# Second read of one half tile of x into a shared scratch buffer, added on GpSimd instead of by an accumulating DMA, with reordered loads, stores and reloads

A Trainium2 kernel in raw Bass, reviewed for correctness before it was run.

## The reference

~~~python
import numpy as np
import jax
import jax.numpy as jnp
def _softmax(x, axis=-1):
    return jax.nn.softmax(x, axis=axis)
def _gelu(x):
    return jax.nn.gelu(x, approximate=True)
def _silu(x):
    return jax.nn.silu(x)
def _sigmoid(x):
    return jax.nn.sigmoid(x)
def _layernorm(x, axis=-1, eps=1e-5):
    m = jnp.mean(x, axis=axis, keepdims=True)
    v = jnp.var(x, axis=axis, keepdims=True)
    return (x - m) / jnp.sqrt(v + eps)
def _scatter_add(tgt, idx, src, axis=0):
    return tgt.at[idx].add(src)
def _segment_sum(src, seg, n):
    return jax.ops.segment_sum(src, seg, n)
kernel_name = 'mk_conv_preact_d1_conv_nchw512_abde29'
def setup_inputs(seed: int = 0):
    np.random.seed(seed)
    _w = jnp.asarray
    def _rec_inputs():
        import jax
        import jax.numpy as jnp
        _gk = jax.random.key(seed)
        x = -8.268e-05 + 0.9999 * jax.random.normal(jax.random.fold_in(_gk, 1), (32, 512, 56, 56), jnp.float32)
        return x
    x = _rec_inputs()
    def _L0_conv_setup():
        import jax, jax.numpy as jnp
        import numpy as np
        B, C, H, W = (32, 512, 56, 56)
        key = jax.random.key(seed)
        k1, k2, k3 = jax.random.split(key, 3)
        x = jax.random.normal(k1, (B, C, H, W), dtype=jnp.float32)
        scale = 1.0 / np.sqrt(C)
        W1 = jax.random.normal(k2, (C, C), dtype=jnp.float32) * scale
        W3 = jax.random.normal(k3, (C, C), dtype=jnp.float32) * scale
        return {'x': x, 'W1': W1, 'W3': W3}
    _L0_conv_all = _L0_conv_setup()
    _L0_conv_in = {k: v for k, v in _L0_conv_all.items() if k in ('W1', 'W3', )}
    del _L0_conv_all
    return {
        "x": x,
        "L0_conv_W1": _L0_conv_in["W1"],
        "L0_conv_W3": _L0_conv_in["W3"],
    }
def reference(x, L0_conv_W1, L0_conv_W3):
    import jax
    import jax.numpy as jnp
    def _L0_conv_ref(x, W1, W3):
        import jax, jax.numpy as jnp
        import numpy as np
        B, C, H, W = (32, 512, 56, 56)
        x = jax.nn.relu(x)
        avg_region = jnp.mean(x, axis=(2, 3), keepdims=True)
        peak_region = jnp.max(x, axis=(2, 3), keepdims=True)
        x = jnp.where(peak_region - avg_region < 0.5, 0.0, x)
        cmax = jnp.max(x, axis=1, keepdims=True)
        cmean = jnp.mean(x, axis=1, keepdims=True)
        bb = 1.0 - jnp.exp(-jnp.abs(cmax - cmean))
        x = bb * x
        x_max = jnp.max(x, axis=(2, 3), keepdims=True)
        pooled = jnp.mean(x, axis=(2, 3))
        control1 = jax.nn.sigmoid(pooled @ W1.T)[:, :, None, None]
        control3 = jax.nn.relu(pooled @ W3.T)
        control3 = jnp.where(control3 < 1.0, 1.2, control3)[:, :, None, None]
        thres = control1 * control3 * x_max
        return jnp.where(x < thres, 0.0, x)
    def _gn(v, G=32, eps=1e-5):
        B_, C_, H_, W_ = v.shape
        g = v.reshape(B_, G, C_ // G, H_, W_)
        m = jnp.mean(g, axis=(2, 3, 4), keepdims=True)
        s = jnp.var(g, axis=(2, 3, 4), keepdims=True)
        return ((g - m) / jnp.sqrt(s + eps)).reshape(v.shape)
    def _ln_c(v, eps=1e-6):
        m = jnp.mean(v, axis=1, keepdims=True)
        s = jnp.var(v, axis=1, keepdims=True)
        return (v - m) / jnp.sqrt(s + eps)
    def _ln_t(v, eps=1e-5):
        m = jnp.mean(v, axis=-1, keepdims=True)
        s = jnp.var(v, axis=-1, keepdims=True)
        return (v - m) / jnp.sqrt(s + eps)
    def _to_tokens(v):
        B_, C_, H_, W_ = v.shape
        return v.reshape(B_, C_, H_ * W_).transpose(0, 2, 1)
    def _from_tokens(t, like):
        B_, C_, H_, W_ = like.shape
        return t.transpose(0, 2, 1).reshape(B_, C_, H_, W_)
    x = x + _L0_conv_ref(_gn(x), L0_conv_W1, L0_conv_W3)
    return x
_drawn_inputs = setup_inputs
def setup_inputs(seed=0):
    import zlib
    import numpy as np
    out = dict(_drawn_inputs(seed))
    spreads = {}
    factors = {'L0_conv_W3': 7.162}
    for name, (base, spread) in spreads.items():
        noise = np.random.default_rng([zlib.crc32(name.encode()), seed]).standard_normal(out[name].shape)
        drawn = base * np.exp(spread * noise) if base else spread * noise
        out[name] = jnp.asarray(drawn.astype(out[name].dtype))
    for name, factor in factors.items():
        out[name] = (out[name] * factor).astype(out[name].dtype)
    return out
~~~

## The kernel before

This version passed the check below.

~~~python
from contextlib import ExitStack
import concourse.bass as bass
from concourse import mybir
F32 = mybir.dt.float32
FP8 = mybir.dt.float8e4
I32 = mybir.dt.int32
ALU = mybir.AluOpType
ACT = mybir.ActivationFunctionType
AX = mybir.AxisListType
P = 128
GROUPS = 32
GN_EPS = 1e-5
PEAK_MARGIN = 0.5
CONTROL_FLOOR = 1.0
CONTROL_DEFAULT = 1.2
SUBSET = 96
XCHUNK = 448
FOLD = 224
MEAN_ROW = 512
XR = 3
IN_PLACE = (0, 1)
KEPT_X = (2, 3)
LOAD_ORDER = (2, 0, 1, 3)
RELU_ORDER = (0, 1, 2, 3)
KEEP_ORDER = (0, 1, 2, 3)
class Steps:
    def __init__(self, eng, sem):
        self.eng, self.sem, self.done = eng, sem, 0
    def step(self, ins):
        self.done += 1
        ins.then_inc(self.sem, 1)
    def wait(self, back=0):
        if self.done > back:
            self.eng.wait_ge(self.sem, self.done - back)
def gated_sparsifier(nc, x, w1, w3, out):
    B, C, H, W = x.shape
    HW = H * W
    T = C // P
    HALF = HW // 2
    PER_GROUP = C // GROUPS
    NBLK = -(-HW // P)
    LAST_W = HW - P * (NBLK - 1)
    NT = -(-NBLK // 2)
    NX = HW // XCHUNK
    NM = -(-HW // MEAN_ROW)
    MEAN_COLS = MEAN_ROW // P
    GROUP_T = (0, 3, 6, 9, NT)
    NG = len(GROUP_T) - 1
    GBLK = [min(2 * t, NBLK) for t in GROUP_T]
    GPIX = [min(P * b, HW) for b in GBLK]
    GMAX = max(GPIX[g + 1] - GPIX[g] for g in range(NG))
    SUMS = ((0, 2), (2, 3), (3, 4))
    NS = len(SUMS)
    PIECES = ((0, HALF // 2), (HALF // 2, HALF), (HALF, HW))
    assert T == 4 and NBLK == 25 and LAST_W == 64 and NX * XCHUNK == HW and NM == 7 and GMAX == 832
    x_tiles = x.rearrange("b (t p) h w -> b p t (h w)", p=P)
    out_tiles = out.rearrange("b (t p) h w -> b p t (h w)", p=P)
    with ExitStack() as ctx:
        def sb(name, shape, dt=F32):
            return ctx.enter_context(nc.sbuf_tensor(name, shape, dt))
        def ps(name, shape):
            return ctx.enter_context(nc.psum_tensor(name, shape, F32))
        def sem(name):
            return ctx.enter_context(nc.semaphore(name))
        xs = sb("xs", [P, XR, T, HW])
        rs = sb("rs", [P, 2, len(KEPT_X), HW])
        wt = sb("wt", [P, 2, T, C])
        junk = sb("junk", [P, HW], FP8)
        rows = sb("rows", [P, C])
        control_sb = rows[:, :]
        mean_rows = rows[:, 0:MEAN_ROW]
        ident = sb("ident", [P, P])
        group_avg = sb("group_avg", [P, P])
        group_pick = sb("group_pick", [P, P])
        group_of = sb("group_of", [P, 8])
        row_group = sb("row_group", [P, 8])
        row_tile = sb("row_tile", [P, T])
        sel = sb("sel", [P, T, 32])
        chan_avg = sb("chan_avg", [P, 63])
        row_pick = sb("row_pick", [P, NM])
        ones = sb("ones", [P, 1])
        half_neg = sb("half_neg", [P, T])
        squares = sb("squares", [P, T + 2])
        row_sum = sb("row_sum", [P, 1])
        row_mean = sb("row_mean", [P, T])
        gst = sb("gst", [P, 2, T])
        gsq = sb("gsq", [P, T])
        gvar = sb("gvar", [P, T])
        geps = sb("geps", [P, T])
        rstd = sb("rstd", [P, T])
        shift = sb("shift", [P, T])
        tile_sum = sb("tile_sum", [P, T])
        warm = sb("warm", [P, 1])
        rsum = sb("rsum", [P, T])
        peak = sb("peak", [P, T])
        margin = sb("margin", [P, T])
        fails = sb("fails", [P, T])
        flag = sb("flag", [1, 1], I32)
        fold = sb("fold", [P, 2, FOLD])
        neg_mean = sb("neg_mean", [P, T])
        fkeep = sb("fkeep", [P, T])
        max_and_mean = sb("max_and_mean", [P, NM * MEAN_COLS, 2])
        diff = sb("diff", [P, NBLK])
        absd = sb("absd", [P, NBLK])
        bb = sb("bb", [P, NBLK])
        ymax_parts = sb("ymax_parts", [P, T, NG])
        ymax = sb("ymax", [P, T])
        pooled = sb("pooled", [P, T, NS])
        logits = sb("logits", [P, 2 * T])
        exp_neg = sb("exp_neg", [P, T])
        den = sb("den", [P, T])
        control1 = sb("control1", [P, T])
        c3_high = sb("c3_high", [P, T])
        c3_low = sb("c3_low", [P, T])
        control3 = sb("control3", [P, T])
        control = sb("control", [P, T])
        thres = sb("thres", [P, T])
        ps_turn = ps("ps_turn", [P, 2, 2, 512])
        ps_gate = ps("ps_gate", [P, 2, 1024])
        small0 = ps_gate[:, 0, GMAX:1024]
        small1 = ps_gate[:, 1, GMAX:1024]
        ps_mean_rows = ps_gate[:, 0, 512:512 + MEAN_ROW]
        ps_count = small0[0:1, P:P + 1]
        ps_group = small1[:, 0:2 * T].rearrange("p (a t) -> p a t", t=T)
        ps_rows_turned = ps_gate[:, 1, 512:512 + C]
        ps_logit_parts = ps_rows_turned.rearrange("p (o k m r) -> p m o k r", o=T, k=2, m=2)[:, :, :, :, 0:NS]
        ps_means = small0[:, P + 4:P + 4 + NM * MEAN_COLS].rearrange("p (i j) -> p i j", j=NM)
        mean_in_place = max_and_mean[:, :, :].rearrange("p (j i) c -> p i j c", i=MEAN_COLS)[:, :, :, 1]
        ps_rowsum = ps_gate[:, 1, 0:XCHUNK]
        ps_control_rows = ps_gate[:, 0, 0:C]
        ps_tile_sums = [ps_turn[:, n // 2, n % 2, 0:XCHUNK] for n in range(T)]
        x_loaded = [[[sem(f"x_loaded_{p}_{t}_{h}") for h in range(2)] for t in range(T)] for p in range(XR)]
        x_stored = [[[sem(f"x_stored_{p}_{t}_{h}") for h in range(2)] for t in range(T)] for p in range(XR)]
        x_added = [[[sem(f"x_added_{p}_{t}_{h}") for h in range(2)] for t in range(len(IN_PLACE))]
                   for p in range(XR)]
        w_loaded = [sem("w1_loaded"), sem("w3_loaded")]
        pool_const = sem("pool_const")
        ident_ready = sem("ident_ready")
        const_step = sem("const_step")
        consts_ready = sem("consts_ready")
        w_turned = sem("w_turned")
        wt_ready = sem("wt_ready")
        act_step = sem("act_step")
        dve_step = sem("dve_step")
        pool_step = sem("pool_step")
        mask_step = sem("mask_step")
        sx_summed = sem("sx_summed")
        first_tile_summed = sem("first_tile_summed")
        first_sum_ready = sem("first_sum_ready")
        first_mean_ready = sem("first_mean_ready")
        first_group_sums = sem("first_group_sums")
        first_group_copied = sem("first_group_copied")
        first_affine_ready = sem("first_affine_ready")
        out_added = [[sem(f"out_added_{t}_{h}") for h in range(2)] for t in range(len(IN_PLACE))]
        x_in_out = [[sem(f"x_in_out_{t}_{h}") for h in range(2)] for t in range(len(IN_PLACE))]
        squared = sem("squared")
        row_mean_ready = sem("row_mean_ready")
        group_sums = sem("group_sums")
        group_copied = sem("group_copied")
        affine_ready = sem("affine_ready")
        relu_done = sem("relu_done")
        fails_ready = sem("fails_ready")
        count_ready = sem("count_ready")
        flag_ready = sem("flag_ready")
        r_final = sem("r_final")
        t_filled = sem("t_filled")
        t_read = sem("t_read")
        mean_rows_mm = sem("mean_rows_mm")
        mean_rows_copied = sem("mean_rows_copied")
        means_mm = sem("means_mm")
        means_ready = sem("means_ready")
        diffed = sem("diffed")
        bb_ready = sem("bb_ready")
        bb_rows = sem("bb_rows")
        gated = sem("gated")
        pooled_ready = sem("pooled_ready")
        control_rows = sem("control_rows")
        control_copied = sem("control_copied")
        logits_mm = sem("logits_mm")
        logits_ready = sem("logits_ready")
        exp_neg_ready = sem("exp_neg_ready")
        kept = sem("kept")
        added = sem("added")
        added_last = sem("added_last")
        def x_tile(s, t):
            return xs[:, s % XR, t, :]
        def r_tile(s, t):
            if t in IN_PLACE:
                return x_tile(s, t)
            return rs[:, s % 2, t - KEPT_X[0], :]
        def half(tile, h):
            return tile[:, HALF * h:HALF * (h + 1)]
        def dram_half(tiles, s, t, h):
            return tiles[s:s + 1, :, t, HALF * h:HALF * (h + 1)].rearrange("b p f -> (b p) f")
        def wait_loaded(eng, s, t):
            for h in range(2):
                eng.wait_ge(x_loaded[s % XR][t][h], 16 * (s // XR + 1))
        def gpix(tile, g, upto=None):
            return tile[:, GPIX[g]:GPIX[g + 1 if upto is None else upto]]
        block = ctx.enter_context(nc.Block())
        @block.sync
        def _(sp):
            def load(s, t, h):
                if s >= XR:
                    sp.wait_ge(x_stored[s % XR][t][h], 16 * (s // XR))
                sp.dma_start(half(x_tile(s, t), h), dram_half(x_tiles, s, t, h)
                             ).then_inc(x_loaded[s % XR][t][h], 16)
            def store(s, t, h):
                if s == B - 1:
                    sp.wait_ge(added_last, 2 * (t - KEPT_X[0]) + h + 1)
                elif t in IN_PLACE:
                    sp.wait_ge(x_added[s % XR][t][h], 16 * (s // XR + 1))
                else:
                    sp.wait_ge(added, 4 * s + 2 * (t - KEPT_X[0]) + h + 1)
                sp.dma_start(dram_half(out_tiles, s, t, h), half(x_tile(s, t), h)
                             ).then_inc(x_stored[s % XR][t][h], 16)
            for t in LOAD_ORDER:
                for h in range(2):
                    load(0, t, h)
            for m, w in enumerate((w1, w3)):
                sp.dma_start(rs[:, 1, m, 0:T * C].rearrange("p (k c) -> p k c", k=T),
                             w.rearrange("(k p) c -> p k c", p=P)).then_inc(w_loaded[m], 16)
            for s in range(1, XR):
                for t in LOAD_ORDER:
                    for h in range(2):
                        load(s, t, h)
            for s in range(B - 1):
                nxt = s + XR
                def reload(t, h):
                    if nxt < B:
                        load(nxt, t, h)
                    elif nxt == B and t in IN_PLACE:
                        sp.dma_start(dram_half(out_tiles, B - 1, t, h), dram_half(x_tiles, B - 1, t, h)
                                     ).then_inc(x_in_out[t][h], 16)
                store(s, 2, 0)
                store(s, 0, 0)
                store(s, 0, 1)
                store(s, 2, 1)
                store(s, 1, 0)
                store(s, 1, 1)
                reload(2, 0)
                store(s, 3, 0)
                reload(0, 0)
                reload(0, 1)
                reload(2, 1)
                store(s, 3, 1)
                reload(1, 0)
                reload(1, 1)
                reload(3, 0)
                reload(3, 1)
            for t in KEPT_X:
                for h in range(2):
                    store(B - 1, t, h)
            for p in range(XR):
                for t in range(T):
                    for h in range(2):
                        if p == (B - 1) % XR and t in IN_PLACE:
                            sp.wait_ge(x_stored[p][t][h], 16 * ((B - 1 - p) // XR))
                            sp.wait_ge(out_added[t][h], 16)
                        else:
                            sp.wait_ge(x_stored[p][t][h], 16 * ((B - 1 - p) // XR + 1))
        @block.tensor
        def _(pe):
            def turn(s, i):
                n = NT * s + i
                if n >= 2:
                    pe.wait_ge(t_read, n - 1)
                for b in range(2 * i, min(2 * i + 2, NBLK)):
                    w = min(P, HW - P * b)
                    for t in range(T):
                        mm = pe.transpose(ps_turn[0:w, n % 2, b - 2 * i, P * t:P * (t + 1)],
                                          r_tile(s, t)[:, P * b:P * b + w], ident[:, :])
                mm.then_inc(t_filled, 1)
            def mean_rows_of(s):
                if s > 0:
                    pe.wait_ge(gated, T * (NG * s - 1))
                for n in range(T * NM):
                    t, j, k = n // NM, n % NM, n % 4
                    w = min(MEAN_ROW, HW - MEAN_ROW * j)
                    mm = pe.matmul(ps_mean_rows[32 * k:32 * k + 32, 0:w], chan_avg[:, 31 - j:63 - j],
                                   r_tile(s, t)[:, MEAN_ROW * j:MEAN_ROW * j + w], start=(n < 4),
                                   stop=(n >= T * NM - 4), skip_group_check=True, tile_position=(0, 32 * k))
                mm.then_inc(mean_rows_mm, 1)
            def turn_means(s):
                pe.wait_ge(mean_rows_copied, s + 1)
                for i in range(MEAN_COLS):
                    mm = pe.matmul(ps_means[:, i, :], mean_rows[:, P * i:P * (i + 1)], row_pick[:, :],
                                   start=True, stop=True)
                mm.then_inc(means_mm, 1)
            def spread(s, g):
                n = NG * s + g
                if n >= 2:
                    pe.wait_ge(gated, T * (n - 1))
                pe.wait_ge(bb_ready, n + 1)
                for b in range(GBLK[g], GBLK[g + 1]):
                    w = min(P, HW - P * b)
                    first = P * (b - GBLK[g])
                    mm = pe.matmul(ps_gate[:, g % 2, first:first + w], bb[0:w, b:b + 1].to_broadcast([w, P]),
                                   ident[0:w, 0:w], start=True, stop=True)
                mm.then_inc(bb_rows, 1)
            def keep_clock(s, n):
                pe.wait_ge(t_read, NT * s + NT - 1)
                for _ in range(n):
                    pe.matmul(ps_turn[:, NT * (s + 1) % 2, 0, :], ident[:, :], wt[:, 0, 0, :], start=True,
                              stop=True, skip_group_check=True)
            def sum_x(s, tiles):
                if s > 1:
                    pe.wait_ge(gated, NG * T * (s - 1))
                for n in tiles:
                    t = LOAD_ORDER[n]
                    wait_loaded(pe, s, t)
                    for c in range(NX):
                        q = NX * n + c
                        k = q % 4
                        mm = pe.matmul(ps_rowsum[32 * k:32 * k + 32, :], sel[:, t, :],
                                       x_tile(s, t)[:, XCHUNK * c:XCHUNK * (c + 1)],
                                       start=(q < 4), stop=(q >= NX * T - 4),
                                       skip_group_check=True, tile_position=(0, 32 * k))
                if n == T - 1:
                    mm.then_inc(sx_summed, 1)
            def first_tile_sum(n):
                t = LOAD_ORDER[n]
                wait_loaded(pe, 0, t)
                for c in range(NX):
                    k = c % 4
                    mm = pe.matmul(ps_tile_sums[n][32 * k:32 * k + 32, :], sel[:, t, :],
                                   x_tile(0, t)[:, XCHUNK * c:XCHUNK * (c + 1)], start=(c < 4), stop=(c >= NX - 4),
                                   skip_group_check=True, tile_position=(0, 32 * k))
                mm.then_inc(first_tile_summed, 1)
            def first_group_stats(n):
                t = LOAD_ORDER[n]
                pe.wait_ge(first_mean_ready, n + 1)
                if n > 0:
                    pe.wait_ge(first_group_copied, n)
                pe.matmul(ps_group[:, 0, t:t + 1], group_pick[:, :], row_mean[:, t:t + 1], start=True, stop=True)
                pe.wait_ge(squared, n + 3)
                mm = pe.matmul(ps_group[:, 1, t:t + 1], group_avg[:, :], squares[:, t:t + 1], start=True,
                               stop=(n > 0), skip_group_check=True)
                if n == 0:
                    for part in range(2):
                        mm = pe.matmul(ps_group[:, 1, t:t + 1], group_avg[:, :], squares[:, T + part:T + part + 1],
                                       start=False, stop=(part == 1), skip_group_check=True)
                mm.then_inc(first_group_sums, 1)
            def group_stats(s):
                pe.wait_ge(row_mean_ready, s)
                if s > 1:
                    pe.wait_ge(logits_ready, s - 1)
                pe.matmul(ps_group[:, 0, :], group_pick[:, :], row_mean[:, :], start=True, stop=True)
                pe.wait_ge(squared, (T + 2) * (s + 1))
                first = LOAD_ORDER[0]
                pe.matmul(ps_group[:, 1, :], group_avg[:, :], squares[:, 0:T], start=True, stop=False,
                          skip_group_check=True)
                for part in range(2):
                    mm = pe.matmul(ps_group[:, 1, first:first + 1], group_avg[:, :],
                                   squares[:, T + part:T + part + 1], start=False, stop=(part == 1),
                                   skip_group_check=True)
                mm.then_inc(group_sums, 1)
            def count_fails(s):
                pe.wait_ge(fails_ready, s + 1)
                for t in range(T):
                    mm = pe.matmul(ps_count, fails[:, t:t + 1], ones[:, :], start=(t == 0), stop=(t == T - 1))
                mm.then_inc(count_ready, 1)
            def control_products(s, products):
                for k in products:
                    pe.wait_ge(pooled_ready, NS * T * s + T * (NS - 1) + k + 1)
                    for m in range(2):
                        first = 32 * (m + 2 * (k % 2))
                        mm = pe.matmul(ps_control_rows[first:first + NS, :], pooled[:, k, :], wt[:, m, k, :],
                                       start=(k < 2), stop=(k >= T - 2), skip_group_check=True,
                                       tile_position=(0, first))
                if k == T - 1:
                    mm.then_inc(control_rows, 1)
            def control_logits(s):
                pe.wait_ge(control_copied, s + 1)
                for o in range(T):
                    mm = pe.transpose(ps_rows_turned[:, P * o:P * (o + 1)], control_sb[:, P * o:P * (o + 1)],
                                      ident[:, :])
                mm.then_inc(logits_mm, 1)
            pe.wait_ge(consts_ready, 1)
            pe.wait_ge(ident_ready, 1)
            first_tile_sum(0)
            for n in range(1, T):
                first_tile_sum(n)
                first_group_stats(n - 1)
            first_group_stats(T - 1)
            for m in range(2):
                pe.wait_ge(w_loaded[m], 16)
                for k in range(T):
                    n = T * m + k
                    if n < 4:
                        pe.wait_ge(first_sum_ready, n + 1)
                    else:
                        pe.wait_ge(wt_ready, n - 3)
                    for c in range(T):
                        mm = pe.transpose(ps_turn[:, n // 2 % 2, n % 2, P * c:P * (c + 1)],
                                          rs[:, 1, m, C * c + P * k:C * c + P * (k + 1)], ident[:, :])
                    mm.then_inc(w_turned, 1)
            pe.wait_ge(wt_ready, 2 * T)
            count_fails(0)
            for s in range(B):
                pe.wait_ge(r_final, s + 1)
                turn(s, 0)
                turn(s, 1)
                if s > 0:
                    control_products(s - 1, range(T))
                turn(s, 2)
                if s > 0:
                    control_logits(s - 1)
                mean_rows_of(s)
                if s + 1 < B:
                    sum_x(s + 1, range(0, 2))
                turn_means(s)
                if s + 1 < B:
                    sum_x(s + 1, range(2, T))
                turn(s, 3)
                if s + 1 < B:
                    group_stats(s + 1)
                turn(s, 4)
                turn(s, 5)
                turn(s, 6)
                spread(s, 0)
                turn(s, 7)
                turn(s, 8)
                spread(s, 1)
                turn(s, 9)
                turn(s, 10)
                turn(s, 11)
                turn(s, 12)
                spread(s, 2)
                keep_clock(s, 3)
                spread(s, 3)
                if s + 1 < B:
                    count_fails(s + 1)
                    keep_clock(s, 2)
                else:
                    keep_clock(s, 6)
            control_products(B - 1, range(T))
            control_logits(B - 1)
        @block.scalar
        def _(act):
            steps = Steps(act, act_step)
            junk_step = Steps(act, squared)
            def square(s, t, cols, part):
                junk_step.wait()
                junk_step.step(act.activation(junk[:, cols], x_tile(s, t)[:, cols], ACT.Square,
                                              scale=float(HW) ** -0.5, accum_out=squares[:, part:part + 1],
                                              saturate=False))
            def square_piece(s, part):
                t = LOAD_ORDER[0]
                act.wait_ge(x_loaded[s % XR][t][part // 2], 16 * (s // XR + 1))
                square(s, t, slice(*PIECES[part]), T + part if part < 2 else t)
            def square_tile(s, n):
                t = LOAD_ORDER[n]
                wait_loaded(act, s, t)
                square(s, t, slice(0, HW), t)
            def row_means(s):
                act.wait_ge(sx_summed, s)
                junk_step.wait()
                steps.step(act.activation(junk[:, 0:XCHUNK], ps_rowsum, ACT.Identity,
                                          scale=-1.0 / (PER_GROUP * HW), accum_out=row_sum[:, :],
                                          saturate=False))
                steps.wait()
                act.activation(row_mean[:, :], row_tile[:, :], ACT.Identity, scale=row_sum[:, :]
                               ).then_inc(row_mean_ready, 1)
            def copy_group(s):
                act.wait_ge(group_sums, s)
                act.activation(gst[:, :, :], ps_group, ACT.Identity).then_inc(group_copied, 1)
            def relu(s, t):
                if s == 0:
                    act.wait_ge(first_affine_ready, LOAD_ORDER.index(t) + 1)
                else:
                    act.wait_ge(affine_ready, s)
                if t in KEPT_X and s == 1:
                    act.wait_ge(w_turned, 2 * T)
                if t in KEPT_X and s >= 2:
                    act.wait_ge(added, 4 * (s - 2) + 2 * (t - KEPT_X[0]) + 2)
                act.activation(r_tile(s, t), x_tile(s, t), ACT.Relu, bias=shift[:, t:t + 1],
                               scale=rstd[:, t:t + 1], accum_out=rsum[:, t:t + 1]).then_inc(relu_done, 1)
            def copy_mean_rows(s):
                act.wait_ge(mean_rows_mm, s + 1)
                act.activation(mean_rows[:, :], ps_mean_rows, ACT.Identity).then_inc(mean_rows_copied, 1)
            def copy_means(s):
                act.wait_ge(means_mm, s + 1)
                act.activation(mean_in_place, ps_means, ACT.Identity, scale=-1.0).then_inc(means_ready, 1)
            def gate_values(s, g):
                c = slice(GBLK[g], GBLK[g + 1])
                act.wait_ge(diffed, NG * s + g + 1)
                steps.step(act.activation(absd[:, c], diff[:, c], ACT.Abs))
                steps.wait()
                steps.step(act.activation(absd[:, c], absd[:, c], ACT.Exp, scale=-1.0))
                steps.wait()
                act.activation(bb[:, c], absd[:, c], ACT.Identity, scale=-1.0, bias=ones[:, :]
                               ).then_inc(bb_ready, 1)
            def pool_sum(s, j, t):
                a, b = SUMS[j]
                act.wait_ge(gated, NG * T * s + T * (b - 1) + t + 1)
                y = gpix(r_tile(s, t), a, b)
                act.activation(y, y, ACT.Identity, accum_out=pooled[:, t, j:j + 1]).then_inc(pooled_ready, 1)
            def copy_control(s):
                act.wait_ge(control_rows, s + 1)
                act.activation(control_sb, ps_control_rows, ACT.Identity).then_inc(control_copied, 1)
            def control_exp(s):
                act.wait_ge(logits_ready, s + 1)
                act.activation(exp_neg[:, :], logits[:, 0:T], ACT.Exp, scale=-1.0).then_inc(exp_neg_ready, 1)
            act.wait_ge(ident_ready, 1)
            act.activation(warm[:, :], ident[:, 0:1], ACT.Square)
            act.wait_ge(consts_ready, 1)
            for part in range(3):
                square_piece(0, part)
            square_tile(0, 1)
            relu(0, LOAD_ORDER[0])
            square_tile(0, 2)
            relu(0, LOAD_ORDER[1])
            square_tile(0, 3)
            relu(0, LOAD_ORDER[2])
            relu(0, LOAD_ORDER[3])
            for s in range(B):
                has_next = s + 1 < B
                if has_next:
                    square_piece(s + 1, 0)
                if s > 0:
                    copy_control(s - 1)
                if has_next:
                    square_piece(s + 1, 1)
                if s > 0:
                    control_exp(s - 1)
                if has_next:
                    square_piece(s + 1, 2)
                    square_tile(s + 1, 1)
                    square_tile(s + 1, 2)
                copy_mean_rows(s)
                if has_next:
                    square_tile(s + 1, 3)
                copy_means(s)
                if has_next:
                    row_means(s + 1)
                gate_values(s, 0)
                if has_next:
                    copy_group(s + 1)
                    relu(s + 1, RELU_ORDER[0])
                gate_values(s, 1)
                if has_next:
                    relu(s + 1, RELU_ORDER[1])
                    relu(s + 1, RELU_ORDER[2])
                gate_values(s, 2)
                pool_sum(s, 0, 0)
                pool_sum(s, 0, 1)
                if has_next:
                    relu(s + 1, RELU_ORDER[3])
                gate_values(s, 3)
                pool_sum(s, 0, 2)
                pool_sum(s, 0, 3)
                for j in range(1, NS):
                    for t in range(T):
                        pool_sum(s, j, t)
            copy_control(B - 1)
            control_exp(B - 1)
        @block.vector
        def _(dve):
            steps = Steps(dve, dve_step)
            consts = Steps(dve, const_step)
            def first_mean(n):
                t = LOAD_ORDER[n]
                dve.wait_ge(first_tile_summed, n + 1)
                dve.tensor_reduce(tile_sum[:, n:n + 1], ps_tile_sums[n], AX.X, ALU.add).then_inc(first_sum_ready, 1)
                dve.wait_ge(first_sum_ready, n + 1)
                dve.tensor_scalar(row_mean[:, t:t + 1], tile_sum[:, n:n + 1], -1.0 / (PER_GROUP * HW), None, ALU.mult
                                  ).then_inc(first_mean_ready, 1)
            def first_group_copy(n):
                t = LOAD_ORDER[n]
                dve.wait_ge(first_group_sums, n + 1)
                dve.tensor_copy(gst[:, :, t:t + 1], ps_group[:, :, t:t + 1]).then_inc(first_group_copied, 1)
            dve.memset(chan_avg[:, :], 0.0)
            dve.memset(ones[:, :], 1.0)
            dve.memset(max_and_mean[:, :, :], 0.0)
            dve.memset(ps_gate[:, 0, :], 0.0)
            dve.memset(half_neg[:, :], -0.5)
            consts.step(dve.memset(sel[:, :, :], 0.0))
            consts.wait()
            dve.memset(chan_avg[:, 31:32], 1.0 / C)
            dve.wait_ge(ident_ready, 1)
            dve.tensor_reduce(row_tile[:, :], ident[:, :].rearrange("p (k t g) -> p t k g", k=4, t=T), AX.XY,
                              ALU.add)
            dve.tensor_reduce(row_pick[:, :], ident[:, :].rearrange("p (k r) -> p r k", k=4)[:, 0:NM, :], AX.X,
                              ALU.add)
            dve.tensor_reduce(row_group[:, :], ident[:, :].rearrange("p (a g) -> p g a", g=8), AX.X, ALU.add)
            consts.step(dve.tensor_reduce(group_of[:, :], ident[:, :].rearrange("p (g c) -> p g c", g=8), AX.X,
                                          ALU.add))
            consts.wait()
            for t in range(T):
                dve.tensor_copy(sel[:, t, 8 * t:8 * (t + 1)], group_of[:, :])
            for g in range(8):
                dve.tensor_copy(group_pick[:, PER_GROUP * g:PER_GROUP * (g + 1)],
                                row_group[:, g:g + 1].to_broadcast([P, PER_GROUP]))
                ins = dve.tensor_scalar(group_avg[:, PER_GROUP * g:PER_GROUP * (g + 1)],
                                        group_of[:, g:g + 1].to_broadcast([P, PER_GROUP]), 1.0 / PER_GROUP, None,
                                        ALU.mult)
            ins.then_inc(consts_ready, 1)
            first_mean(0)
            for n in range(1, T):
                first_mean(n)
                first_group_copy(n - 1)
            first_group_copy(T - 1)
            for n in range(2 * T):
                dve.wait_ge(w_turned, n + 1)
                dve.tensor_scalar(wt[:, n // T, n % T, :], ps_turn[:, n // 2 % 2, n % 2, :], 1.0 / HW, None,
                                  ALU.mult).then_inc(wt_ready, 1)
            def peaks(s):
                dve.wait_ge(relu_done, T * (s + 1))
                a, b = IN_PLACE[0], KEPT_X[0]
                dve.tensor_reduce(peak[:, a:b], xs[:, s % XR, a:b, 0:SUBSET], AX.X, ALU.max)
                steps.step(dve.tensor_reduce(peak[:, b:T], rs[:, s % 2, :, 0:SUBSET], AX.X, ALU.max))
            def margins(s):
                steps.wait()
                steps.step(dve.scalar_tensor_tensor(margin[:, :], rsum[:, :], -1.0 / HW, peak[:, :],
                                                    ALU.mult, ALU.add))
            def find_fails(s):
                steps.wait()
                dve.tensor_scalar(fails[:, :], margin[:, :], PEAK_MARGIN, None, ALU.is_lt
                                  ).then_inc(fails_ready, 1)
            def read_count(s):
                dve.wait_ge(count_ready, s + 1)
                if s > 0:
                    dve.wait_ge(r_final, s)
                dve.tensor_copy(flag[:, :], ps_count).then_inc(flag_ready, 1)
            def block_max(s, i):
                n = NT * s + i
                dve.wait_ge(t_filled, n + 1)
                if i < NT - 1:
                    ins = dve.tensor_reduce(max_and_mean[:, 2 * i:2 * i + 2, 0], ps_turn[:, n % 2, :, :], AX.X, ALU.max)
                else:
                    ins = dve.tensor_reduce(max_and_mean[0:LAST_W, 2 * i:2 * i + 1, 0], ps_turn[0:LAST_W, n % 2, 0:1, :],
                                            AX.X, ALU.max)
                ins.then_inc(t_read, 1)
            def differ(s, g):
                c = slice(GBLK[g], GBLK[g + 1])
                dve.wait_ge(t_read, NT * s + GROUP_T[g + 1])
                dve.wait_ge(means_ready, s + 1)
                dve.tensor_reduce(diff[:, c], max_and_mean[:, c, :], AX.X, ALU.add).then_inc(diffed, 1)
            def gate(s, g, t):
                if t == 0:
                    dve.wait_ge(bb_rows, NG * s + g + 1)
                y = gpix(r_tile(s, t), g)
                n = GPIX[g + 1] - GPIX[g]
                dve.tensor_tensor_reduce(out=y, in0=y, in1=ps_gate[:, g % 2, 0:n], scale=1.0, scalar=0.0,
                                         op0=ALU.mult, op1=ALU.max, accum_out=ymax_parts[:, t, g:g + 1]
                                         ).then_inc(gated, 1)
            def top(s):
                dve.wait_ge(gated, NG * T * (s + 1))
                steps.step(dve.tensor_reduce(ymax[:, :], ymax_parts[:, :, :], AX.X, ALU.max))
            def control_sums(s):
                dve.wait_ge(logits_mm, s + 1)
                dve.tensor_reduce(logits[:, :].rearrange("p (m o) -> p m o", m=2), ps_logit_parts, AX.XY, ALU.add
                                  ).then_inc(logits_ready, 1)
                dve.wait_ge(logits_ready, s + 1)
                dve.scalar_tensor_tensor(c3_high[:, :], logits[:, T:2 * T], CONTROL_FLOOR,
                                         logits[:, T:2 * T], ALU.is_ge, ALU.mult)
                steps.step(dve.tensor_scalar(c3_low[:, :], logits[:, T:2 * T], CONTROL_FLOOR, CONTROL_DEFAULT,
                                             ALU.is_lt, ALU.mult))
            def threshold(s):
                steps.wait()
                steps.step(dve.tensor_tensor(control3[:, :], c3_high[:, :], c3_low[:, :], ALU.add))
                dve.wait_ge(exp_neg_ready, s + 1)
                steps.step(dve.tensor_scalar(den[:, :], exp_neg[:, :], 1.0, None, ALU.add))
                steps.wait(back=1)
                steps.step(dve.tensor_tensor(control[:, :], control3[:, :], ymax[:, :], ALU.mult))
                steps.wait(back=1)
                steps.step(dve.reciprocal(control1[:, :], den[:, :]))
                steps.wait()
                steps.step(dve.tensor_tensor(thres[:, :], control[:, :], control1[:, :], ALU.mult))
            def keep_tile(s, t):
                r = r_tile(s, t)
                dve.scalar_tensor_tensor(r, r, thres[:, t:t + 1], r, ALU.is_ge, ALU.mult).then_inc(kept, 1)
            peaks(0)
            margins(0)
            find_fails(0)
            read_count(0)
            for s in range(B):
                block_max(s, 0)
                block_max(s, 1)
                block_max(s, 2)
                if s > 0:
                    control_sums(s - 1)
                    threshold(s - 1)
                if s > 0:
                    steps.wait()
                    for t in KEEP_ORDER[0:3]:
                        keep_tile(s - 1, t)
                differ(s, 0)
                if s > 0:
                    keep_tile(s - 1, KEEP_ORDER[3])
                for i in range(3, 6):
                    block_max(s, i)
                differ(s, 1)
                for i in range(3):
                    block_max(s, 6 + i)
                    gate(s, 0, i)
                gate(s, 0, 3)
                differ(s, 2)
                for i in range(4):
                    block_max(s, 9 + i)
                    gate(s, 1, i)
                differ(s, 3)
                nxt = s + 1
                for t in range(T):
                    gate(s, 2, t)
                if nxt < B:
                    peaks(nxt)
                    margins(nxt)
                    find_fails(nxt)
                gate(s, 3, 0)
                if nxt < B:
                    read_count(nxt)
                for t in range(1, T):
                    gate(s, 3, t)
                top(s)
            last = B - 1
            control_sums(last)
            threshold(last)
            steps.wait()
            for t in IN_PLACE:
                keep_tile(last, t)
            for t in KEPT_X:
                keep_tile(last, t)
                dve.wait_ge(kept, T * last + t + 1)
                for h in range(2):
                    o = half(x_tile(last, t), h)
                    dve.tensor_tensor(o, o, half(r_tile(last, t), h), ALU.add).then_inc(added_last, 1)
        @block.gpsimd
        def _(pool):
            steps = Steps(pool, pool_step)
            masks = Steps(pool, mask_step)
            pool.memset(ident[:, :], 0.0).then_inc(pool_const, 1)
            pool.wait_ge(pool_const, 1)
            pool.affine_select(out=ident[:, :], in_=ident[:, :], compare_op=ALU.not_equal, fill=1.0, base=0,
                               pattern=[[-1, P]], channel_multiplier=1).then_inc(ident_ready, 1)
            pool.wait_ge(consts_ready, 1)
            def first_affine(n):
                t = LOAD_ORDER[n]
                c = slice(t, t + 1)
                pool.wait_ge(first_group_copied, n + 1)
                steps.step(pool.tensor_tensor(gsq[:, c], gst[:, 0, c], gst[:, 0, c], ALU.mult))
                steps.wait()
                steps.step(pool.tensor_tensor(gvar[:, c], gst[:, 1, c], gsq[:, c], ALU.subtract))
                steps.wait()
                steps.step(pool.tensor_scalar(geps[:, c], gvar[:, c], 0.0, GN_EPS, ALU.max, ALU.add))
                steps.wait()
                steps.step(pool.tensor_tensor(rstd[:, c], geps[:, c], half_neg[:, c], ALU.pow))
                steps.wait()
                pool.tensor_tensor(shift[:, c], gst[:, 0, c], rstd[:, c], ALU.mult).then_inc(first_affine_ready, 1)
            def affine(s):
                pool.wait_ge(group_copied, s)
                steps.step(pool.tensor_tensor(gsq[:, :], gst[:, 0, :], gst[:, 0, :], ALU.mult))
                steps.wait()
                steps.step(pool.tensor_tensor(gvar[:, :], gst[:, 1, :], gsq[:, :], ALU.subtract))
                steps.wait()
                steps.step(pool.tensor_scalar(geps[:, :], gvar[:, :], 0.0, GN_EPS, ALU.max, ALU.add))
                steps.wait()
                steps.step(pool.tensor_tensor(rstd[:, :], geps[:, :], half_neg[:, :], ALU.pow))
                steps.wait()
                pool.tensor_tensor(shift[:, :], gst[:, 0, :], rstd[:, :], ALU.mult).then_inc(affine_ready, 1)
            def any_peak(s, t):
                r = r_tile(s, t)
                for c in range(HW // FOLD):
                    masks.wait()
                    masks.step(pool.tensor_scalar(fold[:, c % 2, :], r[:, FOLD * c:FOLD * (c + 1)], neg_mean[:, t:t + 1],
                                                  PEAK_MARGIN, ALU.add, ALU.is_ge))
                    if c > 0:
                        masks.wait()
                        masks.step(pool.tensor_tensor(fold[:, c % 2, :], fold[:, 0, :], fold[:, 1, :], ALU.add))
                total = fold[:, (HW // FOLD - 1) % 2, :]
                a = FOLD
                while a > 1:
                    b = a - a // 2
                    masks.wait()
                    masks.step(pool.tensor_tensor(total[:, 0:a // 2], total[:, 0:a // 2], total[:, b:a], ALU.add))
                    a = b
                masks.wait()
                masks.step(pool.tensor_scalar(fkeep[:, t:t + 1], total[:, 0:1], 0.5, None, ALU.is_ge))
            def mask_channels(s):
                masks.step(pool.tensor_scalar(neg_mean[:, :], rsum[:, :], -1.0 / HW, None, ALU.mult))
                for t in range(T):
                    any_peak(s, t)
                masks.wait()
                for t in range(T):
                    masks.step(pool.tensor_scalar(r_tile(s, t), r_tile(s, t), fkeep[:, t:t + 1], None, ALU.mult))
                masks.wait()
                pool.sem_inc(r_final, 1)
            def settle_channels(s):
                pool.wait_ge(flag_ready, s + 1)
                open_channels = pool.value_load(flag[0:1, 0:1], min_val=0, max_val=C)
                done = masks.done
                with pool.If(open_channels > 0):
                    mask_channels(s)
                with pool.Else():
                    pool.sem_inc(mask_step, masks.done - done)
                    pool.sem_inc(r_final, 1)
            for n in range(T):
                first_affine(n)
            settle_channels(0)
            for s in range(B):
                if s > 0:
                    for t in IN_PLACE:
                        pool.wait_ge(kept, T * (s - 1) + KEEP_ORDER.index(t) + 1)
                        for h in range(2):
                            pool.dma_start(half(x_tile(s - 1, t), h), dram_half(x_tiles, s - 1, t, h),
                                           accum_op=ALU.add).then_inc(x_added[(s - 1) % XR][t][h], 16)
                if s + 1 < B:
                    affine(s + 1)
                if s > 0:
                    pool.wait_ge(kept, T * s)
                    for t in KEPT_X:
                        for h in range(2):
                            o = half(x_tile(s - 1, t), h)
                            pool.tensor_tensor(o, o, half(r_tile(s - 1, t), h), ALU.add).then_inc(added, 1)
                if s + 1 < B:
                    settle_channels(s + 1)
            for t in IN_PLACE:
                pool.wait_ge(kept, T * (B - 1) + t + 1)
                for h in range(2):
                    pool.wait_ge(x_in_out[t][h], 16)
                    pool.dma_start(dram_half(out_tiles, B - 1, t, h), half(x_tile(B - 1, t), h),
                                   accum_op=ALU.add).then_inc(out_added[t][h], 16)
_INS = ["x", "L0_conv_W1", "L0_conv_W3"]
def kernel(**inputs):
    import numpy as np
    import concourse.bacc as bacc
    from concourse.bass_utils import run_bass_kernel_spmd
    nc = bacc.Bacc("TRN2", target_bir_lowering=False, num_devices=1, dynamic_dma_scratch_size=1024)
    arrays, args = {}, []
    for name in _INS:
        a = np.ascontiguousarray(inputs[name])
        arrays[f"in_{name}"] = a
        args.append(nc.dram_tensor(f"in_{name}", a.shape, mybir.dt.from_np(a.dtype), kind="ExternalInput").ap())
    shape = inputs["x"].shape
    args.append(nc.dram_tensor("out_0", shape, F32, kind="ExternalOutput").ap())
    gated_sparsifier(nc, *args)
    r = run_bass_kernel_spmd(nc, [arrays], core_ids=[0])
    return r.results[0]["out_0"]
~~~

## The change

For each sample but the last, the first half of channel tile 1 no longer gets its residual through an accumulating GpSimd DMA. The sync queue reads that half of x again into an SBUF scratch, and GpSimd adds it with a `tensor_tensor`. The scratch shares its bytes with the ScalarE junk output and the row staging, in the part of each trip where both are idle. `FOLD` is halved to pay for the space, the load order is shifted so that tile 1 comes last, and the store and reload orders so that its first half does.

~~~diff
--- before.py
+++ after.py
@@ -14,14 +14,15 @@
 CONTROL_FLOOR = 1.0
 CONTROL_DEFAULT = 1.2
 SUBSET = 96
 XCHUNK = 448
-FOLD = 224
+FOLD = 112
 MEAN_ROW = 512
 XR = 3
 IN_PLACE = (0, 1)
 KEPT_X = (2, 3)
-LOAD_ORDER = (2, 0, 1, 3)
+AGAIN = 1
+LOAD_ORDER = (2, 0, 3, 1)
 RELU_ORDER = (0, 1, 2, 3)
 KEEP_ORDER = (0, 1, 2, 3)
 class Steps:
     def __init__(self, eng, sem):
@@ -64,10 +65,11 @@
             return ctx.enter_context(nc.semaphore(name))
         xs = sb("xs", [P, XR, T, HW])
         rs = sb("rs", [P, 2, len(KEPT_X), HW])
         wt = sb("wt", [P, 2, T, C])
-        junk = sb("junk", [P, HW], FP8)
-        rows = sb("rows", [P, C])
+        scratch = sb("scratch", [P, HALF])
+        junk = scratch[:, 0:HW // 4].bitcast(FP8)
+        rows = scratch[:, HALF - C:HALF]
         control_sb = rows[:, :]
         mean_rows = rows[:, 0:MEAN_ROW]
         ident = sb("ident", [P, P])
         group_avg = sb("group_avg", [P, P])
@@ -132,8 +134,10 @@
         x_loaded = [[[sem(f"x_loaded_{p}_{t}_{h}") for h in range(2)] for t in range(T)] for p in range(XR)]
         x_stored = [[[sem(f"x_stored_{p}_{t}_{h}") for h in range(2)] for t in range(T)] for p in range(XR)]
         x_added = [[[sem(f"x_added_{p}_{t}_{h}") for h in range(2)] for t in range(len(IN_PLACE))]
                    for p in range(XR)]
+        x_again = sem("x_again")
+        again_added = sem("again_added")
         w_loaded = [sem("w1_loaded"), sem("w3_loaded")]
         pool_const = sem("pool_const")
         ident_ready = sem("ident_ready")
         const_step = sem("const_step")
@@ -207,8 +211,10 @@
                              ).then_inc(x_loaded[s % XR][t][h], 16)
             def store(s, t, h):
                 if s == B - 1:
                     sp.wait_ge(added_last, 2 * (t - KEPT_X[0]) + h + 1)
+                elif t == AGAIN and h == 0:
+                    sp.wait_ge(again_added, s + 1)
                 elif t in IN_PLACE:
                     sp.wait_ge(x_added[s % XR][t][h], 16 * (s // XR + 1))
                 else:
                     sp.wait_ge(added, 4 * s + 2 * (t - KEPT_X[0]) + h + 1)
@@ -231,24 +237,28 @@
                         load(nxt, t, h)
                     elif nxt == B and t in IN_PLACE:
                         sp.dma_start(dram_half(out_tiles, B - 1, t, h), dram_half(x_tiles, B - 1, t, h)
                                      ).then_inc(x_in_out[t][h], 16)
+                sp.wait_ge(means_ready, s + 2)
+                if s + 2 < B:
+                    sp.wait_ge(row_mean_ready, s + 3)
+                sp.dma_start(scratch[:, :], dram_half(x_tiles, s, AGAIN, 0)).then_inc(x_again, 16)
                 store(s, 2, 0)
                 store(s, 0, 0)
                 store(s, 0, 1)
                 store(s, 2, 1)
-                store(s, 1, 0)
                 store(s, 1, 1)
                 reload(2, 0)
                 store(s, 3, 0)
                 reload(0, 0)
                 reload(0, 1)
                 reload(2, 1)
                 store(s, 3, 1)
-                reload(1, 0)
                 reload(1, 1)
+                store(s, 1, 0)
                 reload(3, 0)
                 reload(3, 1)
+                reload(1, 0)
             for t in KEPT_X:
                 for h in range(2):
                     store(B - 1, t, h)
             for p in range(XR):
@@ -515,8 +525,10 @@
             relu(0, LOAD_ORDER[2])
             relu(0, LOAD_ORDER[3])
             for s in range(B):
                 has_next = s + 1 < B
+                if s > 1:
+                    act.wait_ge(again_added, s - 1)
                 if has_next:
                     square_piece(s + 1, 0)
                 if s > 0:
                     copy_control(s - 1)
@@ -552,8 +564,9 @@
                 pool_sum(s, 0, 3)
                 for j in range(1, NS):
                     for t in range(T):
                         pool_sum(s, j, t)
+            act.wait_ge(again_added, B - 1)
             copy_control(B - 1)
             control_exp(B - 1)
         @block.vector
         def _(dve):
@@ -801,9 +814,9 @@
             for s in range(B):
                 if s > 0:
                     for t in IN_PLACE:
                         pool.wait_ge(kept, T * (s - 1) + KEEP_ORDER.index(t) + 1)
-                        for h in range(2):
+                        for h in range(1 if t == AGAIN else 0, 2):
                             pool.dma_start(half(x_tile(s - 1, t), h), dram_half(x_tiles, s - 1, t, h),
                                            accum_op=ALU.add).then_inc(x_added[(s - 1) % XR][t][h], 16)
                 if s + 1 < B:
                     affine(s + 1)
@@ -812,8 +825,11 @@
                     for t in KEPT_X:
                         for h in range(2):
                             o = half(x_tile(s - 1, t), h)
                             pool.tensor_tensor(o, o, half(r_tile(s - 1, t), h), ALU.add).then_inc(added, 1)
+                    o = half(x_tile(s - 1, AGAIN), 0)
+                    pool.wait_ge(x_again, 16 * s)
+                    pool.tensor_tensor(o, o, scratch[:, :], ALU.add).then_inc(again_added, 1)
                 if s + 1 < B:
                     settle_channels(s + 1)
             for t in IN_PLACE:
                 pool.wait_ge(kept, T * (B - 1) + t + 1)
~~~

## The check

The check is the build for the chip, then a run in the instruction-level simulator with its race detector on. The run must end, and the outputs must be finite and agree with the reference within bounds. The ways it can end:

A. it passes
B. a data race: two accesses to the same memory (SBUF, PSUM or DRAM) that nothing orders, a PSUM bank conflict among them
C. a semaphore race: a wait that different increments can meet, or an increment or clear that is not ordered with a wait and can change what the wait sees
D. deadlock or hang: instructions wait on each other for ever, whether the build finds the cycle, the simulator stops, or the run times out
E. NaN or inf turns up in an output or on the way
F. wrong values: finite, but they differ from the reference by more than the check allows
G. a read of memory that was never written or still holds another tile's data, or an access out of bounds
H. the build refuses the kernel: no space, an operand or instruction that the hardware rules do not allow, or a check of the builder such as low-precision accumulation
I. the chip stops the program with an error

## The review, before the run

**Scratch layout.** `scratch` is 1568 fp32 columns. `junk` takes words 0–783 (3136 FP8 bytes) and `rows` takes words 1056–1567. The two are disjoint, so within a trip they behave as before. The new DMA overwrites both, so it must follow their last use and precede their next use.

**Who orders the scratch.** In ScalarE trip k the users are:
- the squares of sample k+1 and `row_means(k+1)` (junk);
- `copy_control(k-1)` and `copy_mean_rows(k)` (rows), which TensorE reads in `control_logits` and `turn_means`.

For sample s the DMA should go out in trip s+1, after `copy_means(s+1)` and `row_means(s+2)`. ScalarE takes the scratch back at the top of trip s+2 with `act.wait_ge(again_added, s - 1)`, which is s+1 in the DMA's terms. `sp.wait_ge(means_ready, s + 2)` is right: `copy_means(s+1)` brings that count to s+2, and it covers TensorE's reads.

**The count of `row_mean_ready` (least trusted).** The only increment is at the end of `row_means`. It is first called in trip 0 as `row_means(1)`, because sample 0 uses `first_mean_ready`. After `row_means(k)` the count is therefore k. `group_stats(s)` agrees: `pe.wait_ge(row_mean_ready, s)`. The use to be covered is `row_means(s+2)`, which gives s+2, but the sync queue waits for `sp.wait_ge(row_mean_ready, s + 3)`.

Tracing s=0:
- SP waits for `row_mean_ready` ≥ 3, before `x_again` and before every store. Only `row_means(3)`, in ScalarE trip 2, gives the third increment.
- ScalarE trip 2 opens with `again_added` ≥ 1, ahead of `row_means(3)`. Trips 0 and 1 have no such wait, so the count stands at 2.
- GpSimd at s=1 runs `affine(2)` and the kept-tile adds, then stops at `pool.wait_ge(x_again, 16 * s)` = 16. That precedes both the `again_added` increment and `settle_channels(2)`.
- `x_again` comes only from the SP DMA behind the first wait.

This is a closed cycle: SP → ScalarE → GpSimd → SP. Nothing else increments these semaphores. TensorE then starves on `r_final` ≥ 3, and VectorE behind it.

The totals also fail without the cycle. At s=29 (B=32) the guard `s + 2 < B` holds and the wait is for 32, but `row_means` runs only for samples 1–31, which is 31 increments.

**Other counts, safe.** `x_again` rises by 16 per sample and `again_added` by 1. `store(s,1,0)` waits for s+1, and `act.wait_ge(again_added, B - 1)` matches 31 adds. `x_added[..][1][0]` is no longer used for samples before the last. The final waits use `x_stored` and `out_added`.

**Load order, safe.** The `LOAD_ORDER` users (`first_affine`, `relu(0, ...)`, `squares`, `sum_x` among them) all index through it. Tile 2 still comes first, so its three-piece square is unchanged. Weights sit in `rs[:, 1]`, which `relu(0, ·)` does not touch.

**In-place add, safe.** GpSimd adds tile 1's first half after `pool.wait_ge(kept, T * s)`. The later reload waits on that half's `x_stored`.

**Space and build.** The scratch costs 1088 bytes per partition more than the old pair and `fold` gives back 896, so the net is +192. The total is about 227,800 of 229,376 bytes before padding and the 1 KiB DMA scratch. That is tight, and padding of each small tensor could decide it. The If/Else balance of `mask_step` becomes 4·63+5 = 257 in one `sem_inc`, against 149 before. A limit at 255 would be refused at build, though nothing shown states one. The size-changing `bitcast(FP8)` is also new.

**Numerics.** A plain fp32 add replaces the DMA accumulate, and `FOLD` = 112 divides 3136 exactly. No concern.

**Races before the stall.** The new DMA is never issued, so its overlap with junk or rows cannot be reported. The earlier trips keep the old ordering.

Chances: A 2%, B 3%, C 1%, D 82%, E 0%, F 1%, G 1%, H 10%, I 0%.
Forecast: D.

## The result

The version was refused by the build.

~~~text
AssertionError: ran out of SBUF while allocating tensor control1 (dt.float32[128, 4]); need 16B, have 16B (base=229328, top=229344)
  line 853, in kernel: gated_sparsifier(nc, *args)
  line 114, in gated_sparsifier: control1 = sb("control1", [P, T])
  line 61, in sb: return ctx.enter_context(nc.sbuf_tensor(name, shape, dt))
~~~

## The repair

A later version passed the same check. Against the failing version:

~~~diff
--- before.py
+++ after.py
@@ -15,7 +15,7 @@
 CONTROL_DEFAULT = 1.2
 SUBSET = 96
 XCHUNK = 448
-FOLD = 112
+FOLD = 56
 MEAN_ROW = 512
 XR = 3
 IN_PLACE = (0, 1)
@@ -240,7 +240,7 @@
                                      ).then_inc(x_in_out[t][h], 16)
                 sp.wait_ge(means_ready, s + 2)
                 if s + 2 < B:
-                    sp.wait_ge(row_mean_ready, s + 3)
+                    sp.wait_ge(row_mean_ready, s + 2)
                 sp.dma_start(scratch[:, :], dram_half(x_tiles, s, AGAIN, 0)).then_inc(x_again, 16)
                 store(s, 2, 0)
                 store(s, 0, 0)
~~~

## Which parts matter

Each of these was run through the same check:

- only the part of the repair at lines 18 to 18 (from `FOLD = 112`) of the failing version: deadlocked ("DeadlockException: Deadlock detected! / simulate(): machine quiescent with 18 timeline(s) still parked — deadlock: /   core 0 I-12665: parked on SemWait { wait: SyncWait { sync_type: semaphore, id: 199, ant_name: Some("t_filled"), wait_mode: sem_ge_imm, wait_value: Some(27), wait_reg: None }, receive_overhead_ns: 7 }")
- only the part of the repair at lines 243 to 243 (from `sp.wait_ge(row_mean_ready, s + 3)`) of the failing version: was refused by the build, as before

## Why

**The fault.** The change makes the SBUF tensors need more room than the allocator has. These lines decide it:

- `scratch = sb("scratch", [P, HALF])` takes 1568 × 4 = 6272 bytes per partition. The old `junk` (3136) and `rows` (2048) took 5184. That is +1088.
- `FOLD = 112` makes `fold` 2 × 112 × 4 = 896 bytes, where it was 1792. That is −896.

The net growth is 192 bytes per partition.

**How the message comes about.** The tensors declared before `control1` sum to 227,676 bytes, yet the tool reports `base=229328`. If each tensor starts on a multiple of 32 bytes, the same list puts `den` at offset 228,160. Adding 1,152 bytes for what lies below places it at 229,312, so it ends at 229,328, which is the reported base. `dynamic_dma_scratch_size=1024` would account for 1,024 of those bytes.

The next start on a multiple of 32 is 229,344, which is already `top`. That explains why "need 16B, have 16B" is a refusal.

`control1` and the five tensors after it would end at 229,344 + 5 × 32 + 16 = 229,520, which is 176 bytes over `top`. On the same rule the old version ended 192 bytes lower, at 229,328. It fitted with 16 bytes to spare, which agrees with its passing build. A growth of 192 into a margin of 16 leaves 176 missing.

**What the repair does.** `FOLD = 56` makes `fold` 448 bytes and frees 448 more, so the last tensor ends at 229,072. This cures the shortage: the tensors then fit. 3136 is divisible by 56, so `any_peak` still covers every column. The part runs agree: with only this line the build passed, and without it the build refused as before.

**The second fault.** The other repaired line has nothing to do with the refusal. With only `FOLD` repaired, the run deadlocked.

- On the sync queue at s=0, `sp.wait_ge(row_mean_ready, s + 3)` stands before the DMA that raises `x_again`, and before every store and reload. It waits for 3.
- On GpSimd at s=1, `pool.wait_ge(x_again, 16 * s)` stands before the `again_added` increment and before `settle_channels(2)`.
- On ScalarE at s=2, `act.wait_ge(again_added, s - 1)` stands before `row_means(3)`, which makes the third `row_mean_ready` increment.

So the sync queue waits for ScalarE, ScalarE for GpSimd, and GpSimd for the sync queue. `row_means(3)` also needs sample 3, whose loads come after the stuck wait.

TensorE then lacks `r_final` ≥ 3. The printed park on `t_filled` with value 27 is 13 × 2 + 0 + 1, which is VectorE's `block_max(2, 0)`.

Waiting for `s + 2` cures this. ScalarE's `row_means(s+2)` brings the count to exactly s+2, so the DMA still follows the last junk write of trip s+1.

**Not settled.** No run prints the 32-byte rule; it is inferred from the reported `base` and `top` and from the old version's fit, and the 1,152 bytes are simply the remainder. What fills the other 128 bytes below the tensors, and the 32 bytes between `top` and 229,376, is not shown. Only one of the 18 parked timelines is printed.

## On a chip

No program was built, so nothing could run on a chip. The SBUF — State Buffer page of the Trainium skill gives trn2 224 KiB (229,376 bytes) of active memory per partition, with an unbacked hole above it; in the inferred layout the last tensor would end at 229,520, inside that hole. Without the inferred padding the tensors would fit, since the raw sizes plus the 1 KiB DMA scratch come to 228,796 bytes.

## The review in hindsight

The review found the right place but did not finish the sum: "That is tight, and padding of each small tensor could decide it." It had the net +192 and about 227,800 raw bytes, and left the padding as a possibility with 10% on H.

Counting with a 32-byte rounding would have pointed to the refusal. Thirty-five of the tensors are smaller than 32 bytes or not a multiple of it, among them every `[P, T]` of 16 bytes. Rounded up to 32 the whole list is 228,384 bytes; with the 1,024 of DMA scratch that is 229,408, over 229,376 before any other reserve. The rounding rule had to be assumed: 32 bytes pads the list by 612, more than the 580 that were left, while 16 bytes would pad it by 100.

The deadlock it forecast is real: the `row_mean_ready` cycle was traced correctly, and the run with only `FOLD` repaired deadlocked. It comes second, because the build allocates SBUF before any wait can run.

Two other build doubts were groundless. The run with `FOLD` = 56 built with the `bitcast(FP8)` in place, and with an Else branch that adds 4 × 118 + 5 = 477 in one `sem_inc`.

## What to carry to other kernels

When a change adds or merges buffers in a nearly full partition, add up every allocation with a rounding for each small tensor and the reserved scratch, and compare with the previous version's margin. Giving back less than was taken is a failure once that margin is smaller than the difference; here it was 192 bytes against an inferred 16. A build refusal hides every run-time fault behind it, so after a shortage is repaired the new waits still have to be counted against their increments.
